# A change to a kernel

A Trainium2 kernel in raw Bass for eight cores. Each change is traced through the code before it is run; then its result is given, and at the end why.

## The inputs

From the reference program:

~~~python
kernel_name = 'mk_xattn_ffn_d2_seqx_r4_23f0f0'
~~~

The reference program's inputs, by name, type and shape, before any split over the cores:

~~~text
x: float32 [2, 1024, 256]
ctx_1024: float32 [2, 64, 256]
L0_xattn_Wq: float32 [256, 512]
L0_xattn_Wk: float32 [256, 512]
L0_xattn_Wv: float32 [256, 512]
L0_xattn_Wo: float32 [512, 256]
L0_xattn_bo: float32 [256]
L0_ffn_W1: float32 [8, 1024, 256]
L0_ffn_b1: float32 [8, 1024]
L0_ffn_W2: float32 [8, 256, 1024]
L0_ffn_b2: float32 [8, 256]
L1_xattn_Wq: float32 [256, 256]
L1_xattn_Wk: float32 [256, 256]
L1_xattn_Wv: float32 [256, 256]
L1_xattn_Wo: float32 [256, 256]
L1_ffn_gamma_x: float32 [256]
L1_ffn_gamma_slot: float32 [256]
L1_ffn_slot_embeds: float32 [8, 128, 256]
L1_ffn_w1: float32 [256, 1024]
L1_ffn_w2: float32 [1024, 256]
~~~

## The kernel

This version passes the check below. Parts that the changes do not touch are left out, as marked.

~~~python
import numpy as np
import concourse.bass as bass
from concourse import mybir
from contextlib import ExitStack
F32 = mybir.dt.float32
F32R = mybir.dt.float32r
ALU = mybir.AluOpType
ACT = mybir.ActivationFunctionType
AXX = mybir.AxisListType.X
CORES = 8
P = 128
BATCH, TOKENS, D = 2, 1024, 256
TILES = TOKENS // P
GROUPS = CORES // BATCH
GT = TOKENS // GROUPS
KT = D // P
KEYS = 64
H0, DH0 = 8, 64
WK = KEYS // GROUPS
H1, DH1 = 16, 16
PAIRS = H1 // 2
PC = 2 * DH1
INTER = 1024
OC = INTER // P
SLOTS = 1024
SM = SLOTS // P
CS = 2 * P
# ... lines 28 to 72 stand in the diff
PAIR_USERS = [(s[0][0], s[1]) for s in STEPS if s[0] == "T" or s[0] == "L" and s[1] != 3 or s[0] == "L_part" and s[2] == 0]
PAIR_OF = {u: ((n + 1) % 3) for n, u in enumerate(PAIR_USERS)}
PAIR_BEFORE = {u: PAIR_USERS[n - 3] if n >= 3 else None for n, u in enumerate(PAIR_USERS)}
PAIR_BANK = (2, 4, 6)
assert [PAIR_OF[u] for u in (("L", 0), ("L", 1), ("L", 2), ("L", 7), ("T", 6), ("T", 7))] == [1, 2, 0, 1, 2, 0]
PACK = {"ident": P, "ctx": KT * P, "pe": KT * KEYS, "mask_k": P, "mask_v": PC, "gx": KT, "gs": KT, "b1": GROUPS * OC}
def build(nc, x, packed, wq0T, wk0, wv0, wo0, bo, fw, fb2, wkv1T, wqo1T, slot, w1, w2, out):
    es = ExitStack()
    with es:
        base = 1152
        KB = 1024
        def place(name, cols, kb, dt=F32):
            return nc.alloc_sbuf_tensor_at(name, [P, cols], dt, offset=base + int(kb * KB))
        def sem(name):
            return es.enter_context(nc.semaphore(name))
# ... lines 88 to 102 left out
        vw_f = place("vw_f", GROUPS * D, 73)
# ... lines 104 to 107 left out
        z0 = place("z0", GROUPS * D, 133)
        z = [place(f"z{i}", D, 199 + i) for i in range(2)]
        z_hi = [place(f"z_hi{i}", D, 201 + i, F32R) for i in range(2)]
        z_lo = [place(f"z_lo{i}", D, 203 + i, F32R) for i in range(2)]
        probs = place("probs", 2 * P, 209)
        pT_hi = place("pT_hi", 2 * P, 210, F32R)
        pT_lo = place("pT_lo", 2 * P, 211, F32R)
# ... lines 115 to 122 stand in the diff
        q_lo = [place(f"q_lo{i}", KT * GT, kb, F32R) for i, kb in enumerate((193, 173))]
        o_hi = place("o_hi", KT * GT, 195, F32R)
        o_lo = place("o_lo", KT * GT, 197, F32R)
        lnx, xT_hi, xT_lo = {}, {}, {}
# ... lines 127 to 131 left out
        wk0s = place("wk0s", KT * 512, 29)
        wv0s = place("wv0s", KT * 512, 33)
        wq0s = place("wq0s", 4 * D, 37)
        wo0s = place("wo0s", 4 * D, 41)
# ... lines 136 to 146 stand in the diff
        slot_s = place("slot_s", SM * D, 183)
        own_l = place("own_l", SM * GT, 214)
        top = place("top", GT, 163)
        diag = place("diag", GT, 164)
# ... lines 151 to 171 left out
        at = 0
# ... lines 173 to 177 left out
        at = 0
# ... lines 179 to 185 left out
        psum = es.enter_context(nc.psum_tensor("psum", [P, 8 * 512], F32))
        bank = [psum[:, i * 512:(i + 1) * 512] for i in range(8)]
# ... lines 188 to 190 left out
        def pair(u):
            b = 0 if u == ("L", 3) else PAIR_BANK[PAIR_OF[u]]
            return psum[:, b * 512:(b + 2) * 512]
        in_pack, in_k0, in_v0, in_q0, in_o0, in_bo, in_b2, in_kv1, in_qo, in_slot = (
# ... lines 195 to 207 stand in the diff
        xT_psum, xT_hid, xT_lod = sem("xT_psum"), sem("xT_hi_done"), sem("xT_lo_done")
        bn_done, st_ready, fl_done, ve_ready, rs_ready, ln_ready = {}, {}, sem("fl_done"), {}, {}, {}
        for ch in "ABCD":
            bn_done[ch] = sem(f"bn_done{ch}")
            st_ready[ch] = sem(f"st_ready{ch}")
            ve_ready[ch] = sem(f"ve_ready{ch}")
            rs_ready[ch] = sem(f"rs_ready{ch}")
            ln_ready[ch] = sem(f"ln_ready{ch}")
        x_ready = {"B": sem("x1_ready"), "C": sem("x2_ready"), "D": sem("x3_ready")}
        xn_hid, xn_lod = sem("xn_hi_done"), sem("xn_lo_done")
        (sc_psum, mx_done, e_in, e_out, sm_done, rc_done, p_ready, pT_psum, pT_hid, pT_lod, a_out, w_used, c_hid, c_lod, z_prod, z_step,
         z_hid, z_lod, b_out) = (sem(n) for n in (
             "sc_psum", "mx_done", "e_in", "e_out", "sm_done", "rc_done", "p_ready", "pT_psum", "pT_hi_done", "pT_lo_done", "a_out",
             "w_used", "c_hi_done", "c_lo_done", "z_prod", "z_step", "z_hi_done", "z_lo_done", "b_out"))
        (q_psum, q_hid, q_lod, s_psum, s_sig, o_part, o_hid, o_lod, c_out) = (sem(n) for n in (
             "q_psum", "q_hi_done", "q_lo_done", "s_psum", "s_sig", "o_part", "o_hi_done", "o_lo_done", "c_out"))
        (l_own, top_done, top_psum, top_neg, diag_done, spread_psum, own_shift, own_exp, sum_step, sum_psum) = (sem(n) for n in (
# ... lines 225 to 228 left out
        (h_psum, g_act, g_hi, g_lo, p_part, pr_hid, pr_lod, e2_hid, e2_lod, y_psum, y_rec, y_ready) = (sem(n) for n in (
# ... lines 230 to 233 left out
        def f(ap):
            return ap.bitcast(F32)
        def split3(outp, lhs, rhs, start, stop):
            nc.tensor.matmul(outp, lhs[0], rhs[1], start=start, stop=False, skip_group_check=True)
            nc.tensor.matmul(outp, lhs[1], rhs[0], start=False, stop=False, skip_group_check=True)
            return nc.tensor.matmul(outp, lhs[0], rhs[0], start=False, stop=stop, skip_group_check=True)
        def both(hi, lo, start, n):
            return hi[:, start:start + n], lo[:, start:start + n]
        def xT_dst(ch, g):
            tiles = (xTD_hi, xTD_lo) if ch == "D" else (xT_hi[ch], xT_lo[ch])
            s = slice(g * GT, (g + 1) * GT) if ch == "D" else slice(0, GT)
# ... lines 245 to 254 stand in the diff
            was = PAIR_BEFORE[u]
            if was is None:
                return
            if was[0] == "L":
# ... lines 259 to 263 left out
        def _(sp):
            def load_w(g, k):
                part = slice(k * 4 * D, (k + 1) * 4 * D)
                if g >= 2:
                    sp.wait_ge(w_used, 4 * (g - 2) + k + 1)
                    sp.wait_ge(z_prod, 4 * (g - 2) + k + 1)
                sp.dma_start(w12r[g % 2][:, part], fw[g, k]).then_inc(in_w[g % 2][k], 16)
            def load_x(g):
                sp.dma_start(xg(g), x[g]).then_inc(in_x[g], 16)
            def load_pack():
                sp.dma_start(pack[:, :], packed).then_inc(in_pack, 16)
            def load_q0():
                sp.dma_start(wq0s[:, :], wq0T).then_inc(in_q0, 16)
            def load_b2():
                sp.wait_ge(consts, 3)
                sp.dma_start(z0[0:1, :], fb2).then_inc(in_b2, 16)
            def load_kv1():
                sp.dma_start(wkv1s[:, :], wkv1T).then_inc(in_kv1, 16)
            def load_qo():
# ... lines 283 to 315 stand in the diff
            sp.wait_ge(c_out, GROUPS)
            sp.dma_start(w1_f[:, :], w1).then_inc(in_ew1, 16)
            ov = out.rearrange("(t p) d -> t p d", p=P)
            for u in range(2):
                sp.wait_ge(y_ready, u + 1)
                sp.dma_start(ov[u, :, :], y[u][:, :]).then_inc(out_done, 16)
            sp.wait_ge(out_done, 32)
        @block.gpsimd
        def _(pool):
            g_ = nc.gpsimd
            g_.memset(ones[:, :], 1.0).then_inc(consts, 1)
            g_.memset(vB[:, :], 0.0).then_inc(consts, 1)
            g_.memset(z0[:, :], 0.0).then_inc(consts, 1)
            g_.memset(sc["mhalf"], -0.5).then_inc(consts, 1)
            pool.wait_ge(consts, 4)
            def bias(g, k):
# ... lines 332 to 339 left out
            def bias_sum(g, i):
# ... lines 341 to 353 left out
            def rstd(ch, g):
# ... lines 355 to 359 left out
            def zsplit(g):
                pool.wait_ge(z_hid, g + 1)
                g_.tensor_tensor(z_lo[g % 2][:, :], z[g % 2][:, :], f(z_hi[g % 2][:, :]), ALU.subtract).then_inc(z_lod, 1)
            def se_scale():
# ... lines 364 to 366 left out
                g_.tensor_tensor(sc["rss"], sc["ss"], sc["mhalf"], ALU.pow).then_inc(slot_rs, 1)
                pool.wait_ge(slot_rs, 2)
                g_.tensor_scalar(sc["rss"], sc["rss"], float(D) ** 0.5, None, ALU.mult).then_inc(slot_rs, 1)
                pool.wait_ge(slot_rs, 3)
                for i in range(2):
                    rows = slot_s[:, i * (4 * D):(i + 1) * (4 * D)].rearrange("p (m n) -> p m n", m=4)
                    g_.tensor_tensor(rows, rows, sc["rss"][:, 4 * i:4 * i + 4].unsqueeze(2).to_broadcast([P, 4, D]), ALU.mult).then_inc(slot_ready, 1)
            def normed(ch, g):
                pool.wait_ge(xn_hid, g + 1)
                part = slice(g * 2 * D, (g + 1) * 2 * D)
                g_.tensor_tensor(xn_lo[:, part], lnx["D"][:, :], f(xn_hi[:, part]), ALU.subtract).then_inc(xn_lod, 1)
            def heads_v():
                pool.wait_ge(vw_hid, 1)
                g_.tensor_tensor(vw_lo[:, :], vw_f[:, :], f(vw_hi[:, :]), ALU.subtract).then_inc(vw_lod, 1)
            def wqo():
                pool.wait_ge(wqo_hid, 1)
                g_.tensor_tensor(wqo_lo[:, :], wqo_f[:, :], f(wqo_hi[:, :]), ALU.subtract).then_inc(wqo_lod, 1)
# ... lines 384 to 393 stand in the diff
                pool.wait_ge(sum_step, 1)
# ... lines 395 to 401 stand in the diff
        @block.scalar
        def _(act):
            a_ = nc.scalar
            for dst, src, there in ((wk0s, wk0, in_k0), (wv0s, wv0, in_v0), (wo0s, wo0, in_o0)):
                act.dma_start(dst[:, :], src).then_inc(there, 16)
            act.dma_start(bo_s[:, :], bo.to_broadcast([P, D])).then_inc(in_bo, 16)
            def copy(dst, src, done):
                a_.activation(dst, src, ACT.Copy).then_inc(done, 1)
            xT_used = {"A": sc_psum, "B": b_out, "C": q_psum}
            def xT(ch, g):
# ... lines 412 to 415 left out
            def keys():
# ... lines 417 to 420 left out
            def heads_k():
# ... lines 422 to 426 left out
            def heads_v():
                act.wait_ge(vwf_done, 2)
                copy(vw_hi[:, :], vw_f[:, :], vw_hid)
            def softmax(g):
                act.wait_ge(e_in, g + 1)
                a_.activation(probs[:, :], probs[:, :], ACT.Exp, scale=DH0 ** -0.5).then_inc(e_out, 1)
            def probsT(g):
# ... lines 434 to 437 left out
            def l1_keys():
                act.wait_ge(kc_made, 1)
                copy(kc_hi[:, :], kc_f[:, :], kc_hid)
            def wqo():
                act.wait_ge(in_qo, 16)
                copy(wqo_hi[:, :], wqo_f[:, :], wqo_hid)
            def csplit(g):
# ... lines 445 to 447 left out
                copy(c_hi[g % 2][:, :], bank[5], c_hid)
            def zsplit(g):
# ... lines 450 to 452 left out
                copy(z_hi[g % 2][:, :], z[g % 2][:, :], z_hid)
            def squares(i):
                act.wait_ge(in_slot, 16)
                for m in range(4 * i, 4 * i + 4):
                    last = a_.activation(sq[:, m * D:(m + 1) * D], slot_s[:, m * D:(m + 1) * D], ACT.Square, accum_out=sc["ss"][:, m:m + 1])
                last.then_inc(slot_sq, 1)
            def se(q):
# ... lines 460 to 482 stand in the diff
                copy(o_hi[:, :], bank[3], o_hid)
            def normed(ch, g):
                act.wait_ge(ln_ready["D"], 2 * g + 2)
                copy(xn_hi[:, g * 2 * D:(g + 1) * 2 * D], lnx["D"][:, :], xn_hid)
            def logits(m):
# ... lines 488 to 490 left out
                a_.activation(ef[m % 3][:, :], pair(("L", m)), ACT.Exp, bias=sc["ncol"][:, m:m + 1],
                              accum_out=sc["zcol"][:, m:m + 1]).then_inc(l_exp, 1)
                copy(own_l[:, m * GT:(m + 1) * GT], pair(("L", m))[:, 0:GT], l_own)
                act.wait_ge(l_rec, m + 1)
                a_.activation(ef[m % 3][:, :], ef[m % 3][:, :], ACT.Copy, scale=sc["rcol"][:, m:m + 1]).then_inc(l_norm, 1)
            def weights_T(m):
# ... lines 497 to 507 left out
            def w2_(i):
                act.wait_ge(in_ew2, 16)
                copy(quarters(w2_hi, i), quarters(w2_f, i), w2_hid)
            def hidden(c, j):
# ... lines 512 to 516 left out
            def expert(c, j):
                if j == 3:
                    act.wait_ge(p_part, 4 * c + 4)
                    copy(quarters(pr_hi, c), bank[0], pr_hid)
            def spread(i):
                act.wait_ge(own_shift, i + 1)
                half = own_l[:, i * 4 * GT:(i + 1) * 4 * GT]
                a_.activation(half, half, ACT.Exp).then_inc(own_exp, 1)
            def own_split(i):
                act.wait_ge(own_exp, i + 1)
                half = slice(i * 4 * GT, (i + 1) * 4 * GT)
# ... lines 528 to 534 stand in the diff
                    steps[name](*which)
                if (name, *which) == ("softmax", GROUPS - 1):
                    a_.activation(sc["warm"][:, 0:1], ones[:, 0:1], ACT.Sigmoid).then_inc(warmed, 1)
                if (name, *which) == ("S_out", 2):
                    a_.activation(sc["warm"][:, 1:2], ones[:, 0:1], ACT.Gelu).then_inc(warmed, 1)
        @block.vector
        def _(dve):
            v_ = nc.vector
            def low(dst, src, hi, done):
                v_.tensor_tensor(dst, src, f(hi), ALU.subtract).then_inc(done, 1)
            def stats(ch, g):
# ... lines 546 to 553 left out
            def aggr(ch, g):
# ... lines 555 to 566 left out
            def normed(ch, g):
# ... lines 568 to 576 left out
            def xT(ch, g):
# ... lines 578 to 582 left out
            def keys():
# ... lines 584 to 586 left out
            def values():
                dve.wait_ge(consts, 2)
                dve.wait_ge(v0_psum, 1)
                for par in range(2):
                    rows = slice(DH0 * par, DH0 * (par + 1))
                    v_.tensor_copy(vB[rows, :].rearrange("p (n r j) -> p n r j", r=2, j=WK)[:, :, par, :],
                                   bank[1][rows, 0:4 * KEYS].rearrange("p (n j) -> p n j", j=WK)).then_inc(vB_done, 1)
            def heads_k():
# ... lines 595 to 602 left out
            def heads_v():
# ... lines 604 to 611 left out
            def scores_max(g):
# ... lines 613 to 616 left out
            def scores(g):
# ... lines 618 to 621 left out
            def softmax_sum(g):
# ... lines 623 to 626 left out
            def softmax_rec(g):
# ... lines 628 to 631 left out
            def softmax(g):
                dve.wait_ge(rc_done, g + 1)
                v_.tensor_tensor(pv, pv, wide(sc["rc"]), ALU.mult).then_inc(p_ready, 1)
            def probsT(g):
                dve.wait_ge(pT_hid, g + 1)
                low(pT_lo[:, :], bank[3][:, 0:2 * P], pT_hi[:, :], pT_lod)
            def attend(g):
                dve.wait_ge(a_out, g + 1)
                residual("B", g, 6)
            def l1_keys():
                dve.wait_ge(l1_psum, 1)
                v_.tensor_tensor(kc_f[:, :].rearrange("p (c h s) -> p c h s", c=KT, h=2),
                                 bank[7][:, 0:KT * KEYS].rearrange("p (c s) -> p c s", c=KT).unsqueeze(2).to_broadcast([P, KT, 2, KEYS]),
                                 packs["mask_k"].rearrange("p (h s) -> p h s", h=2).unsqueeze(1).to_broadcast([P, KT, 2, KEYS]),
                                 ALU.mult).then_inc(kc_made, 1)
                dve.wait_ge(kc_hid, 1)
                low(kc_lo[:, :], kc_f[:, :], kc_hi[:, :], kc_lod)
            def l1_values():
                dve.wait_ge(l1_psum, 2)
                v_.tensor_tensor(vc[:, :].rearrange("p (m n) -> p m n", n=PC), bank[7][:, 0:D].rearrange("p (m n) -> p m n", n=PC),
                                 packs["mask_v"].unsqueeze(1).to_broadcast([P, PAIRS, PC]), ALU.mult).then_inc(vc_made, 1)
            def csplit(g):
                dve.wait_ge(c_hid, g + 1)
                low(c_lo[g % 2][:, :], bank[5], c_hi[g % 2][:, :], c_lod)
            def ffn(g):
                dve.wait_ge(b_out, g + 1)
                residual("C", g, 4)
            def se_scale():
                v_.tensor_tensor(sc["gg"], packs["gx"], packs["gs"], ALU.mult).then_inc(gg_ready, 1)
            def se(q):
# ... lines 662 to 671 stand in the diff
            def val(g, ct):
                dve.wait_ge(o_hid, g + 1)
                low(o_lo[:, :], bank[3], o_hi[:, :], o_lod)
            def proj(g):
                dve.wait_ge(c_out, g + 1)
                residual("D", g, 3)
            def logits(m):
                dve.wait_ge(l_psum, m + 1)
                v_.tensor_reduce(sc["ncol"][:, m:m + 1], pair(("L", m)), AXX, ALU.max, negate=True).then_inc(l_max, 1)
                dve.wait_ge(l_exp, m + 1)
                v_.reciprocal(sc["rcol"][:, m:m + 1], sc["zcol"][:, m:m + 1]).then_inc(l_rec, 1)
            def weights_T(m):
# ... lines 684 to 693 left out
            def hidden(c, j):
# ... lines 695 to 701 left out
            def expert(c, j):
# ... lines 703 to 705 left out
            def own_top():
                dve.wait_ge(l_own, SM)
                v_.tensor_reduce(top[:, :], own_l[:, :].rearrange("p (m n) -> p n m", m=SM), AXX, ALU.max).then_inc(top_done, 1)
            def own_topT():
# ... lines 710 to 712 left out
                for u in range(2):
                    v_.tensor_scalar(diag[:, u * P:(u + 1) * P], ident, sc["nrow"][:, u:u + 1], None, ALU.mult).then_inc(diag_done, 1)
            def spread(i):
                dve.wait_ge(spread_psum, 1)
                half = own_l[:, i * 4 * GT:(i + 1) * 4 * GT].rearrange("p (m n) -> p m n", m=4)
                v_.tensor_tensor(half, half, bank[7][:, 0:GT].unsqueeze(1).to_broadcast([P, 4, GT]), ALU.add).then_inc(own_shift, 1)
            def own_split(i):
                dve.wait_ge(e2_hid, i + 1)
                half = slice(i * 4 * GT, (i + 1) * 4 * GT)
                low(e2T_lo[:, half], own_l[:, half], e2T_hi[:, half], e2_lod)
            def own_sumT():
                dve.wait_ge(sum_psum, 1)
                v_.reciprocal(sc["rrow"], bank[6][:, 0:2]).then_inc(y_rec, 1)
            def finish():
                dve.wait_ge(y_rec, 1)
                for u in range(2):
                    dve.wait_ge(y_psum, u + 1)
                    v_.scalar_tensor_tensor(out=y[u][:, :], in0=y_bank[u][:, 0:D], scalar=sc["rrow"][:, u:u + 1],
# ... lines 731 to 737 stand in the diff
                if name in steps:
                    steps[name](*which)
        @block.tensor
        def _(pe_):
            mm = nc.tensor.matmul
            def xT(ch, g):
# ... lines 744 to 747 left out
                elif n == 1:
# ... lines 749 to 765 left out
            def warm():
# ... lines 767 to 769 left out
            def keys():
# ... lines 771 to 773 left out
            def values():
                pe_.wait_ge(in_v0, 16)
                project_ctx(1, wv0s, v0_psum)
            def heads_k():
                pe_.wait_ge(in_q0, 16)
                pe_.wait_ge(kT0_done, 1)
                for k in range(KT):
                    for h in range(H0):
                        par, i = h % 2, h // 2
                        rows = slice(DH0 * par, DH0 * (par + 1))
# ... lines 784 to 786 left out
            def heads_v():
                pe_.wait_ge(vB_done, 2)
                pe_.wait_ge(in_o0, 16)
                for g in range(GROUPS):
                    if g == 2:
                        pe_.wait_ge(a_lod, 4)
                    for ct in range(4):
                        rows, b = slice(PC * ct, PC * (ct + 1)), (ct * GROUPS + g) * 2 * WK
# ... lines 795 to 798 left out
            def l1_keys():
                pe_.wait_ge(in_kv1, 16)
                pe_.wait_ge(vwf_done, 1)
                for ct in range(KT):
                    for k in range(KT):
                        last = mm(bank[7][:, ct * KEYS:(ct + 1) * KEYS], wkv1s[:, 2 * k * D + ct * P:2 * k * D + (ct + 1) * P], ctx_s[:, k * P:k * P + KEYS],
                                  start=k == 0, stop=k == KT - 1, skip_group_check=True)
                last.then_inc(l1_psum, 1)
            def l1_values():
                pe_.wait_ge(kc_made, 1)
                for k in range(KT):
                    last = mm(bank[7][:, 0:D], ctx_s[:, k * P:(k + 1) * P], wkv1s[:, (2 * k + 1) * D:(2 * k + 2) * D], start=k == 0, stop=k == KT - 1,
                              skip_group_check=True)
                last.then_inc(l1_psum, 1)
            def se(q):
# ... lines 814 to 823 left out
            def scores(g):
# ... lines 825 to 834 left out
            def probsT(g):
# ... lines 836 to 841 left out
            def attend(g):
# ... lines 843 to 850 left out
            def fuse(g, k):
# ... lines 852 to 854 left out
                for c in (2 * k, 2 * k + 1):
                    w1c, w2c = (4 * k + c % 2) * D, (4 * k + 2 + c % 2) * D
                    for m in range(KT):
                        last = mm(bank[5][:, m * D:(m + 1) * D], w12r[g % 2][:, w1c + m * P:w1c + (m + 1) * P],
                                  w12r[g % 2][:, w2c:w2c + D], start=c == 0 and m == 0, stop=c == OC - 1 and m == KT - 1,
                                  skip_group_check=True)
                last.then_inc(w_used, 1)
            def ffn(g):
# ... lines 863 to 869 left out
                for u in range(2):
# ... lines 871 to 874 left out
                    last = mm(o, ones_r[:, :], z_hi[g % 2][:, :], start=False, stop=True, skip_group_check=True)
                last.then_inc(b_out, 1)
            def query(g):
                pe_.wait_ge(xT_lod, XT_TURN["C", g] + 1)
                if g == 0:
                    pe_.wait_ge(wqo_lod, 1)
                    pe_.wait_ge(e_in, GROUPS)
                else:
                    pe_.wait_ge(q_lod, g)
                for ct in range(KT):
                    for k in range(KT):
# ... lines 886 to 916 stand in the diff
                        pe_.wait_ge(pT_lod, GROUPS)
                    else:
                        pe_.wait_ge(x_ready["D"], g)
# ... lines 920 to 926 stand in the diff
                for u in range(2):
                    for ct in range(KT):
                        last = split3(bank[3][:, u * D:(u + 1) * D], both(o_hi, o_lo, ct * GT + u * P, P),
                                      both(wqo_hi, wqo_lo, (2 * ct + 1) * D, D), ct == 0, ct == KT - 1)
                last.then_inc(c_out, 1)
            def logits(m, start, n):
                for k in range(KT):
                    last = split3(pair(("L", m))[:, start:start + n], both(se_hi, se_lo, k * SLOTS + m * P, P),
                                  both(xTD_hi, xTD_lo, k * TOKENS + start, n), k == 0, k == KT - 1)
                return last
            def L_part(m, g):
# ... lines 938 to 940 left out
                if (m, g) == (0, 0):
                    pe_.wait_ge(x_ready["C"], GROUPS)
# ... lines 943 to 953 left out
            def L(m):
# ... lines 955 to 960 left out
            def weights_T(m):
# ... lines 962 to 964 left out
                    last = nc.tensor.transpose(pair(("T", m))[:, t * P:(t + 1) * P], ef[m % 3][:, t * P:(t + 1) * P], ident)
# ... lines 966 to 978 left out
            def hidden(c, j):
# ... lines 980 to 992 left out
            def expert(c, j):
# ... lines 994 to 1004 left out
            def own_topT():
# ... lines 1006 to 1010 left out
            def spread():
                pe_.wait_ge(diag_done, 2)
                mm(bank[7][:, 0:GT], ones[:, :], diag[:, :], start=True, stop=True, skip_group_check=True).then_inc(spread_psum, 1)
            def own_sumT():
# ... lines 1015 to 1018 left out
            def combine(c):
# ... lines 1020 to 1030 left out
            steps = {"warm": warm, "keys": keys, "values": values, "heads_k": heads_k, "heads_v": heads_v, "xT": xT, "l1_keys": l1_keys, "l1_values": l1_values, "se": se, "scores": scores, "probsT": probsT, "attend": attend,
# ... lines 1032 to 1043 left out
def kernel(**inputs):
# ... lines 1045 to 1066 left out
    for core in range(CORES):
# ... lines 1068 to 1087 left out
    outp = nc.dram_tensor("out_0", (GT, D), F32, kind="ExternalOutput").ap()
# ... lines 1089 to 1092 left out
~~~

## The check

Each version is built for the chip and then run in the instruction-level simulator with its race detector on. The run must end, and the outputs must be finite and agree with the reference within bounds. A version can fail by a data race, a semaphore race, a deadlock, NaN or inf, wrong values, a read of memory that it has not written, or a refusal by the build. The simulator fills memory that was never written with NaN and refuses most reads of bytes that still belong to an earlier tile.

## Change 1, to the kernel above

~~~diff
--- before.py
+++ after.py
@@ -28,45 +28,43 @@
 CHUNKS = SLOTS // CS
 LN_EPS, NORM_EPS = 1e-5, 1e-12
 WARM_UP = 12
-STACKED = 2
 WPARTS = 4
 ORDER = """
-warm stats.A.0 rstd.A.0 ld_x.0 ld_pack ld_q0 rstd.A.1 aggr.A.0 normed.A.0 keys_out keys xT_out.A.0 ld_x.1 stats.A.1 xT.A.0
-heads_k bias.0.0 rstd.A.2 bias.0.1 aggr.A.1 heads_k_out ld_w.0.0 ld_x.2 values ld_w.0.1 values_out heads_v_lo ld_x.3 ld_w.0.2
-scores.0 fuse.0.0 bias.0.2 scores_max.0 bias.0.3 scores_out.0 softmax.0 heads_v stats.A.2 bias_sum.0.0 normed.A.1 ld_w.0.3
-aggr.A.2 softmax_sum.0 softmax_rec.0 heads_v_out softmax_out.0 xT.A.1 normed.A.2 xT.A.2 xT_out.A.1 scores.1 bias_sum.0.1
-probsT.0 scores_max.1 scores_out.1 attend.0 ld_slot probsT_out.0 fuse.0.1 ld_b2 scores.2 softmax_sum.1 attend_out.0 stats.B.0
-softmax_rec.1 rstd.A.3 ld_kv1 ld_w.1.2 softmax.1 ld_w.1.0 xT_out.A.2 stats.A.3 aggr.B.0 aggr.A.3 squares.0 softmax_out.1
-probsT.1 fuse.0.2 xT.A.3 zsplit.0 scores_max.2 ld_w.1.1 scores_out.2 rstd.B.0 softmax_sum.2 ld_qo attend.1 ld_w.2.1 se_scale
-bias.1.0 softmax_rec.2 probsT_out.1 normed.A.3 ld_w.1.3 normed.B.0 attend_out.1 xT.B.0 fuse.0.3 scores.3 softmax.2 squares.1
-ld_w.2.2 ld_w.2.3 l1_keys xT_out.A.3 bias.1.1 ffn.0 probsT.2 l1_values softmax_out.2 fuse.1.0 fuse.1.1 se.0 ld_w.2.0
-scores_max.3 xT_out.B.0 csplit.0 l1_keys_out fuse.1.2 ffn_out.0 stats.C.0 bias.1.2 softmax.3 attend.2 fuse.1.3 aggr.C.0 se.1
-scores_out.3 l1_values_out stats.B.1 rstd.C.0 xT.B.1 rstd.B.1 bias.1.3 fuse.2.0 bias_sum.1.0 xT.C.0 fuse.2.1 fuse.2.2
-aggr.B.1 normed.C.0 fuse.2.3 ld_w.3.3 se_out.0 probsT_out.2 bias_sum.1.1 normed.B.1 csplit.1 bias.2.0 probsT.3 ffn.1
-softmax_sum.3 ld_w.3.0 bias.2.1 se.2 attend.3 fuse.3.0 attend_out.2 query.0 xT_out.B.1 fuse.3.1 xT.B.2 softmax_rec.3 fuse.3.2
-stats.B.2 softmax_out.3 aggr.B.2 wqo xT.C.1 zsplit.1 bias.2.2 se.3 ffn.2 rstd.B.2 probsT_out.3 se_out.1 bias.2.3 csplit.2
-ffn_out.1 attend_out.3 wqo_lo query.1 bias_sum.2.0 xT_out.C.0 rstd.C.1 ld_w.3.1 bias_sum.2.1 stats.C.1 ld_w.3.2 aggr.C.1
-normed.B.2 stats.B.3 sig.0.0 se_out.2 sig.0.1 aggr.B.3 xT_out.B.2 query_out.0 zsplit.2 fuse.3.3 bias.3.0 normed.C.1
-xT_out.C.1 sig.0.2 sig.0.3 val.0.0 se_out.3 bias.3.1 val.0.1 ffn_out.2 stats.C.2 aggr.C.2 query_out.1 bias.3.2 xT.B.3
-normed.C.2 xT.C.2 sig_out.0.0 rstd.B.3 sig.1.0 sig_out.0.1 sig_out.0.2 sig.1.1 normed.B.3 proj.0 csplit.3 val.1.0 query.2
-sig_out.0.3 sig.1.2 ffn.3 val_out.0.1 sig.1.3 xT_out.B.3 rstd.C.2 xT_out.C.2 proj_out.0 sig_out.1.0 stats.D.0 bias.3.3
-sig_out.1.1 spread_keys bias_sum.3.0 sig.2.0 bias_sum.3.1 zsplit.3 query_out.2 rstd.D.0 rstd.C.3 aggr.D.0 val.1.1 ffn_out.3
-sig_out.1.2 sig.2.1 sig.2.2 sig.2.3 xT.C.3 proj.1 query.3 sig_out.1.3 sig_out.2.0 stats.C.3 aggr.C.3 val.2.0 val_out.1.1
-normed.C.3 xT.D.0 normed.D.0 sig_out.2.1 val.2.1 sig_out.2.2 xT_out.C.3 sig.3.0 proj_out.1 sig.3.1 sig.3.2 stats.D.1
-normed_out.D.0 aggr.D.1 proj.2 sig_out.2.3 query_out.3 xT_out.D.0 val_out.2.1 normed.D.1 sig.3.3 val.3.0 val.3.1 xT.D.1
-sig_out.3.0 L_part.0.0 proj_out.2 proj.3 sig_out.3.1 stats.D.2 L_part.1.0 rstd.D.1 L_part.0.1 sig_out.3.2 L_part.2.0
-normed_out.D.1 xT.D.2 w2.0 sig_out.3.3 aggr.D.2 val_out.3.1 rstd.D.2 normed.D.2 xT_out.D.1 L_part.1.1 xT.D.3 L_part.0.2
-L_part.0.3 w2.1 proj_out.3 normed_out.D.2 rstd.D.3 stats.D.3 L_part.1.2 aggr.D.3 normed.D.3 L_part.2.1 L_part.2.2 L_part.1.3
-L_part.2.3 xT_out.D.2 xT_out.D.3 L_out.0 T.0 L_out.1 L_out.2 L.3 T_out.0 T.1 L.4 T_out.1 w2.2 normed_out.D.3 L_out.3 L_out.4
-L.5 L_out.5 T_out.2 T.2 T_out.3 S.0 T.3 w2.3 S_out.0 L_out.6 L.6 w1.0 T_out.4 T.4 T.5 S.1 L.7 S.2 T_out.5 hidden.0.0 w1.1
-hidden.0.1 T.6 hidden.0.2 w1.2 w1.3 hidden.0.3 L_out.7 own_top T.7 hidden.1.0 expert.0.0 hidden.1.1 own_topT expert.0.1
-expert.0.2 spread hidden.1.2 hidden_out.0.0 hidden_out.0.1 S_out.1 hidden_out.0.2 hidden.1.3 expert.0.3 S_out.2
-hidden_out.0.3 T_out.6 hidden.2.0 hidden_out.1.0 S.3 expert.1.0 expert.1.1 own_sumT own_topT_out combine.0 T_out.7
-hidden_out.1.1 hidden_out.1.2 expert.1.2 hidden.2.1 spread_out.0 hidden.2.2 spread_out.1 expert.1.3 expert_out.0.3
-own_split.0 hidden.2.3 S_out.3 hidden.3.0 own_split.1 hidden_out.1.3 hidden_out.2.0 hidden_out.2.1 expert_out.1.3
-hidden_out.2.2 expert.2.0 expert.2.1 expert.2.2 hidden_out.2.3 hidden_out.3.0 hidden_out.3.1 expert_out.2.3 combine.1
-hidden.3.1 hidden_out.3.2 expert.2.3 hidden.3.2 hidden_out.3.3 expert_out.3.3 own_sumT_out finish hidden.3.3 expert.3.0
-expert.3.1 expert.3.2 expert.3.3 own_sum combine.2 combine.3
+ld_pack ld_q0 ld_x.0 ld_w.0.0 ld_x.1 ld_w.0.1 ld_w.0.2 ld_w.0.3 ld_x.2 ld_x.3 ld_b2 ld_kv1 ld_w.1.0 ld_w.1.1 ld_w.1.2 ld_w.1.3
+ld_qo ld_slot warm keys keys_out stats.A.0 aggr.A.0 rstd.A.0 values normed.A.0 fuse.0.0 ld_w.2.0 heads_k values_out stats.A.1
+aggr.A.1 heads_k_out bias.0.0 fuse.0.1 ld_w.2.1 xT.A.0 xT_out.A.0 rstd.A.1 heads_v normed.A.1 scores.0 heads_v_out
+scores_max.0 bias.0.1 fuse.0.2 ld_w.2.2 bias.0.2 scores_out.0 bias.0.3 bias_sum.0.0 bias_sum.0.1 stats.A.2 xT.A.1 fuse.0.3
+ld_w.2.3 aggr.A.2 stats.A.3 softmax.0 softmax_sum.0 xT_out.A.1 softmax_rec.0 heads_v_lo rstd.A.2 zsplit.0 l1_keys
+softmax_out.0 probsT.0 csplit.0 scores.1 probsT_out.0 wqo attend.0 fuse.1.0 ld_w.3.0 normed.A.2 scores_max.1 scores_out.1
+fuse.1.1 ld_w.3.1 attend_out.0 softmax.1 xT.A.2 aggr.A.3 bias.1.0 bias.1.1 bias.1.2 bias.1.3 stats.B.0 aggr.B.0 squares.0
+softmax_sum.1 l1_keys_out softmax_rec.1 softmax_out.1 xT_out.A.2 fuse.1.2 ld_w.3.2 squares.1 probsT.1 scores.2 rstd.A.3
+rstd.B.0 normed.B.0 probsT_out.1 xT.B.0 scores_max.2 scores_out.2 softmax.2 normed.A.3 softmax_sum.2 attend.1 fuse.1.3
+ld_w.3.3 xT_out.B.0 attend_out.1 stats.B.1 wqo_lo se_scale xT.A.3 softmax_rec.2 xT_out.A.3 ffn.0 aggr.B.1 bias_sum.1.0
+rstd.B.1 l1_values ffn_out.0 scores.3 csplit.1 softmax_out.2 stats.C.0 probsT.2 l1_values_out probsT_out.2 fuse.2.0
+scores_max.3 se.0 aggr.C.0 scores_out.3 softmax.3 normed.B.1 attend.2 rstd.C.0 normed.C.0 softmax_sum.3 xT.C.0 softmax_rec.3
+attend_out.2 xT_out.C.0 softmax_out.3 se_out.0 bias_sum.1.1 bias.2.0 xT.B.1 query.0 probsT.3 zsplit.1 xT_out.B.1 se.1 bias.2.1
+se_out.1 stats.B.2 bias.2.2 ffn.1 ffn_out.1 se.2 query_out.0 bias.2.3 bias_sum.2.0 stats.C.1 probsT_out.3 fuse.2.1 fuse.2.2
+aggr.C.1 rstd.C.1 aggr.B.2 rstd.B.2 fuse.2.3 se_out.2 normed.C.1 xT.C.1 normed.B.2 bias_sum.2.1 attend.3 xT_out.C.1 se.3
+attend_out.3 xT.B.2 query.1 csplit.2 se_out.3 bias.3.0 xT_out.B.2 sig.0.0 fuse.3.0 stats.B.3 zsplit.2 ffn.2 sig_out.0.0
+query_out.1 ffn_out.2 aggr.B.3 stats.C.2 aggr.C.2 bias.3.1 bias.3.2 bias.3.3 fuse.3.1 sig_out.0.1 sig.0.1 sig_out.0.2 fuse.3.2
+sig_out.0.3 val.0.0 rstd.C.2 normed.C.2 rstd.B.3 xT.C.2 sig.1.0 normed.B.3 xT_out.C.2 val.0.1 bias_sum.3.0 fuse.3.3 xT.B.3
+sig_out.1.0 val_out.0.1 xT_out.B.3 proj.0 proj_out.0 csplit.3 bias_sum.3.1 query.2 stats.D.0 zsplit.3 sig_out.1.1 sig.1.1
+ffn.3 sig_out.1.2 aggr.D.0 query_out.2 val.1.0 sig_out.1.3 sig.2.0 rstd.D.0 ffn_out.3 sig_out.2.0 stats.C.3 aggr.C.3 rstd.C.3
+normed.D.0 val.1.1 normed.C.3 sig_out.2.1 normed_out.D.0 val_out.1.1 sig.2.1 sig_out.2.2 sig_out.2.3 xT.C.3 xT.D.0 xT_out.C.3
+proj.1 query.3 proj_out.1 val.2.0 w2.0 xT_out.D.0 stats.D.1 w2.1 query_out.3 aggr.D.1 val.2.1 val_out.2.1 rstd.D.1 w2.2
+normed.D.1 sig.3.0 sig_out.3.0 normed_out.D.1 sig_out.3.1 proj.2 sig.3.1 sig_out.3.2 proj_out.2 sig_out.3.3 stats.D.2 aggr.D.2
+rstd.D.2 val.3.0 val.3.1 xT.D.1 val_out.3.1 xT_out.D.1 normed.D.2 normed_out.D.2 proj.3 xT.D.2 L_part.0.0 proj_out.3 stats.D.3
+L_part.1.0 aggr.D.3 L_part.0.1 rstd.D.3 xT_out.D.2 L_part.2.0 normed.D.3 normed_out.D.3 xT.D.3 L_part.1.1 xT_out.D.3
+L_part.0.2 L_part.0.3 L_part.1.2 L_part.2.1 L_part.2.2 L_part.1.3 L_out.0 L_part.2.3 T.0 L_out.1 L_out.2 L.3 T_out.0 T.1
+T_out.1 L_out.3 L.4 L_out.4 L.5 T.2 L_out.5 S.0 T_out.2 T.3 T_out.3 w1.0 w1.1 S_out.0 L.6 T.4 L_out.6 T_out.4 w1.2 w1.3 S.1
+T.5 T_out.5 L.7 S_out.1 L_out.7 T.6 own_top T_out.6 S.2 hidden.0.0 hidden_out.0.0 own_topT T.7 T_out.7 hidden.0.1
+hidden_out.0.1 hidden.0.2 hidden_out.0.2 hidden.0.3 own_topT_out S_out.2 S.3 spread w2.3 expert.0.0 expert.0.1 hidden_out.0.3
+hidden.1.0 spread_out.0 spread_out.1 hidden_out.1.0 hidden.1.1 expert.0.2 expert.0.3 hidden_out.1.1 expert_out.0.3 own_sum
+hidden.1.2 hidden_out.1.2 hidden.1.3 hidden_out.1.3 expert.1.0 expert.1.1 expert.1.2 expert.1.3 hidden.2.0 expert_out.1.3
+S_out.3 hidden_out.2.0 hidden.2.1 hidden_out.2.1 hidden.2.2 hidden_out.2.2 hidden.2.3 own_split.0 hidden_out.2.3 expert.2.0
+expert.2.1 hidden.3.0 hidden_out.3.0 expert.2.2 expert.2.3 own_split.1 hidden.3.1 hidden_out.3.1 own_sumT expert_out.2.3
+hidden.3.2 hidden_out.3.2 hidden.3.3 expert.3.0 own_sumT_out expert.3.1 expert.3.2 hidden_out.3.3 expert.3.3 combine.0
+expert_out.3.3 combine.1 combine.2 combine.3 finish
 """
 STEPS = [tuple(int(part) if part.isdigit() else part for part in word.split(".")) for word in ORDER.split()]
 XT_TURN = {s[1:]: n for n, s in enumerate(s for s in STEPS if s[0] == "xT")}
@@ -115,8 +113,6 @@
         wqo_hi = place("wqo_hi", 2 * KT * D, 109, F32R)
         wqo_lo = place("wqo_lo", 2 * KT * D, 113, F32R)
         wqo_f = place("wqo_f", 2 * KT * D, 113)
-        kw = place("kw", PAIRS * P, 141, F32R)
-        q_stack = [place(f"q_stack{i}", PAIRS * GT, 145 + 8 * i, F32R) for i in range(2)]
         vc = place("vc", PAIRS * PC, 161)
         sig = [place(f"sig{i}", 2 * GT, 163 + 2 * i) for i in range(4)]
         q_hi = [place(f"q_hi{i}", KT * GT, kb, F32R) for i, kb in enumerate((191, 171))]
@@ -136,11 +132,9 @@
         wkv1s = place("wkv1s", KT * 2 * D, 45)
         kT0 = place("kT0", 4 * KEYS, 49)
         vB = place("vB", 2 * 4 * KEYS, 50)
-        kc_hi = place("kc_hi", KT * P, 137, F32R)
-        kc_lo = place("kc_lo", KT * P, 138, F32R)
-        kc_f = place("kc_f", KT * P, 138)
-        kz_hi = place("kz_hi", PAIRS * P, 179, F32R)
-        kz_lo = place("kz_lo", PAIRS * P, 175, F32R)
+        kc_hi = place("kc_hi", KT * P, 141, F32R)
+        kc_lo = place("kc_lo", KT * P, 142, F32R)
+        kc_f = place("kc_f", KT * P, 142)
         hcT = place("hcT", KT * KEYS, 139)
         bo_s = place("bo_s", D, 140)
         sq = place("sq", SM * D, 153)
@@ -195,13 +189,12 @@
             sem(n) for n in ("in_pack", "in_k0", "in_v0", "in_q0", "in_o0", "in_bo", "in_b2", "in_kv1", "in_qo", "in_slot"))
         in_x = [sem(f"in_x{i}") for i in range(GROUPS)]
         in_w = [[sem(f"in_w{i}_{k}") for k in range(WPARTS)] for i in range(2)]
-        q_in = [[sem(f"q_in{i}_{k}") for k in range(2)] for i in range(2)]
-        kw_in, in_ew1, in_ew2, out_done = (sem(n) for n in ("kw_in", "in_ew1", "in_ew2", "out_done"))
+        in_ew1, in_ew2, out_done = (sem(n) for n in ("in_ew1", "in_ew2", "out_done"))
         (consts, ones_done, hc_ready, k0_psum, v0_psum, kT0_done, vB_done, bo_done, a_psum, a_hid, a_lod, vw_psum, vwf_done,
-         vw_hid, vw_lod, l1_psum, kc_made, kc_hid, kc_lod, kz_zero, kz_done, vc_made, wqo_hid, wqo_lod) = (sem(n) for n in (
+         vw_hid, vw_lod, l1_psum, kc_made, kc_hid, kc_lod, vc_made, wqo_hid, wqo_lod) = (sem(n) for n in (
              "consts", "ones_done", "hc_ready", "k0_psum", "v0_psum", "kT0_done", "vB_done", "bo_done", "a_psum", "a_hi_done",
              "a_lo_done", "vw_psum", "vwf_done", "vw_hi_done", "vw_lo_done", "l1_psum", "kc_made", "kc_hi_done",
-             "kc_lo_done", "kz_zero", "kz_done", "vc_made", "wqo_hi_done", "wqo_lo_done"))
+             "kc_lo_done", "vc_made", "wqo_hi_done", "wqo_lo_done"))
         slot_sq, slot_rs, slot_ready, gg_ready, se_psum, se_hid, se_lod = (sem(n) for n in (
             "slot_sq", "slot_rs", "slot_ready", "gg_ready", "se_psum", "se_hi_done", "se_lo_done"))
         w1_hid, w1_lod, w2_hid, w2_lod, warmed = (sem(n) for n in ("w1_hi_done", "w1_lo_done", "w2_hi_done", "w2_lo_done", "warmed"))
@@ -245,10 +238,6 @@
             return [t[:, :].rearrange("p (k n) -> p k n", k=KT)[:, :, s] for t in tiles]
         def xT_bank(ch, g):
             return bank[XT_TURN[ch, g] % 2]
-        def kc_rows(t, i):
-            return t[PC * i:PC * (i + 1), :].rearrange("p (c n) -> p c n", c=KT)
-        def kz_rows(t, i):
-            return t[PC * i:PC * (i + 1), :].rearrange("p (c i n) -> p c i n", c=KT, i=4)[:, :, i, :]
         def quarters(t, q):
             return t[:, q * 512:(q + 1) * 512]
         def wait_pair(eng, u):
@@ -283,33 +272,12 @@
                 sp.dma_start(wqo_f[:, :], wqo1T).then_inc(in_qo, 16)
             def load_slot():
                 sp.dma_start(slot_s[:, :], slot).then_inc(in_slot, 16)
-            def l1_keys():
-                sp.wait_ge(kc_hid, 1)
-                sp.wait_ge(kc_lod, 1)
-                for i in range(4):
-                    for s, src in enumerate((kc_hi, kc_hi, kc_lo)):
-                        sp.dma_start(f(kw[PC * s:PC * (s + 1), :]).rearrange("p (c i n) -> p c i n", c=KT, i=4)[:, :, i, :],
-                                     f(src[PC * i:PC * (i + 1), :]).rearrange("p (c n) -> p c n", c=KT)).then_inc(kw_in, 16)
-            def query(g):
-                if g >= STACKED:
-                    return
-                sp.wait_ge(q_lod, g + 1)
-                if g == 1:
-                    sp.wait_ge(slot_sq, 2)
-                if g >= 2:
-                    sp.wait_ge(s_psum, 4 * (g - 1))
-                for i in range(4):
-                    for s, src in enumerate((q_lo[g % 2], q_hi[g % 2], q_hi[g % 2])):
-                        sp.dma_start(f(q_stack[g % 2][PC * s:PC * (s + 1), :]).rearrange("p (c i n) -> p c i n", c=KT, i=4)[:, :, i, :],
-                                     f(src[PC * i:PC * (i + 1), :]).rearrange("p (c n) -> p c n", c=KT)).then_inc(q_in[g % 2][i // 2], 16)
-            steps = {"ld_pack": load_pack, "ld_q0": load_q0, "ld_x": load_x, "ld_w": load_w, "ld_b2": load_b2, "ld_kv1": load_kv1, "ld_qo": load_qo, "ld_slot": load_slot,
-                     "l1_keys_out": l1_keys, "query_out": query}
+            steps = {"ld_pack": load_pack, "ld_q0": load_q0, "ld_x": load_x, "ld_w": load_w, "ld_b2": load_b2, "ld_kv1": load_kv1, "ld_qo": load_qo, "ld_slot": load_slot}
             for name, *which in STEPS:
                 if name in steps:
                     steps[name](*which)
             sp.wait_ge(se_lod, 4)
-            sp.wait_ge(kz_done, 8)
-            sp.wait_ge(kw_in, 12 * 16)
+            sp.wait_ge(l1_psum, 2)
             sp.wait_ge(z_step, 4 * GROUPS)
             sp.wait_ge(b_out, GROUPS)
             sp.dma_start(w2_f[:, :], w2).then_inc(in_ew2, 16)
@@ -384,10 +352,6 @@
             def w2_(i):
                 pool.wait_ge(w2_hid, i + 1)
                 g_.tensor_tensor(quarters(w2_lo, i), quarters(w2_f, i), f(quarters(w2_hi, i)), ALU.subtract).then_inc(w2_lod, 1)
-            def spread_keys():
-                pool.wait_ge(sc_psum, GROUPS)
-                for t in (kz_hi, kz_lo):
-                    g_.memset(f(t[:, :]), 0.0).then_inc(kz_zero, 1)
             def own_sum():
                 pool.wait_ge(own_exp, 2)
                 g_.tensor_tensor(part_sum[:, :], own_l[:, 0:4 * GT], own_l[:, 4 * GT:8 * GT], ALU.add).then_inc(sum_step, 1)
@@ -395,7 +359,7 @@
                 g_.tensor_tensor(part_sum[:, 0:2 * GT], part_sum[:, 0:2 * GT], part_sum[:, 2 * GT:4 * GT], ALU.add).then_inc(sum_step, 1)
                 pool.wait_ge(sum_step, 2)
                 g_.tensor_tensor(part_sum[:, 0:GT], part_sum[:, 0:GT], part_sum[:, GT:2 * GT], ALU.add).then_inc(sum_step, 1)
-            steps = {"heads_v_lo": heads_v, "wqo_lo": wqo, "spread_keys": spread_keys, "own_sum": own_sum, "bias": bias, "bias_sum": bias_sum, "rstd": rstd, "zsplit": zsplit, "se_scale": se_scale, "normed_out": normed, "w2": w2_}
+            steps = {"heads_v_lo": heads_v, "wqo_lo": wqo, "own_sum": own_sum, "bias": bias, "bias_sum": bias_sum, "rstd": rstd, "zsplit": zsplit, "se_scale": se_scale, "normed_out": normed, "w2": w2_}
             for name, *which in STEPS:
                 if name in steps:
                     steps[name](*which)
@@ -460,23 +424,16 @@
                 act.wait_ge(gg_ready, 1)
                 act.wait_ge(se_psum, q + 1)
                 a_.activation(quarters(se_hi, q), bank[7], ACT.Copy, scale=sc["gg"][:, q // 2:q // 2 + 1]).then_inc(se_hid, 1)
-            def spread_keys():
-                act.wait_ge(kz_zero, 2)
-                for i in range(4):
-                    copy(kz_rows(kz_hi, i), kc_rows(kc_hi, i), kz_done)
             def query(g):
                 act.wait_ge(q_psum, g + 1)
-                if g >= 2 + STACKED:
+                if g >= 2:
                     act.wait_ge(s_psum, 4 * (g - 1))
-                elif g >= 2:
-                    for half in range(2):
-                        act.wait_ge(q_in[g % 2][half], 6 * 16 * (g // 2))
                 copy(q_hi[g % 2][:, :], bank[2], q_hid)
             def sig_(g, j):
                 n = 4 * g + j
                 act.wait_ge(s_psum, n + 1)
                 if g >= 1:
-                    act.wait_ge(o_part, 2 * g - 1 + j // 2)
+                    act.wait_ge(o_part, 2 * g)
                 a_.activation(sig[j][:, :], bank[6 + j % 2], ACT.Sigmoid, scale=DH1 ** -0.5).then_inc(s_sig, 1)
             def val(g, ct):
                 act.wait_ge(o_part, 2 * g + 2)
@@ -528,7 +485,7 @@
                 copy(e2T_hi[:, half], own_l[:, half], e2_hid)
             steps = {"keys_out": keys, "heads_k_out": heads_k, "heads_v_out": heads_v, "squares": squares,
                      "xT_out": xT, "softmax": softmax, "probsT_out": probsT, "l1_keys_out": l1_keys, "wqo": wqo, "csplit": csplit, "zsplit": zsplit,
-                     "se_out": se, "spread_keys": spread_keys, "query_out": query, "sig_out": sig_, "val_out": val, "normed_out": normed, "L_out": logits,
+                     "se_out": se, "query_out": query, "sig_out": sig_, "val_out": val, "normed_out": normed, "L_out": logits,
                      "T_out": weights_T, "S_out": slots, "w1": w1_, "w2": w2_, "hidden_out": hidden, "expert_out": expert, "spread_out": spread, "own_split": own_split}
             for name, *which in STEPS:
                 if name in steps:
@@ -662,10 +619,6 @@
                 dve.wait_ge(se_hid, q + 1)
                 v_.scalar_tensor_tensor(out=quarters(se_lo, q), in0=bank[7], scalar=sc["gg"][:, q // 2:q // 2 + 1],
                                         in1=f(quarters(se_hi, q)), op0=ALU.mult, op1=ALU.subtract).then_inc(se_lod, 1)
-            def spread_keys():
-                dve.wait_ge(kz_zero, 2)
-                for i in range(4):
-                    v_.tensor_copy(kz_rows(kz_lo, i), kc_rows(kc_lo, i)).then_inc(kz_done, 1)
             def query(g):
                 dve.wait_ge(q_hid, g + 1)
                 low(q_lo[g % 2][:, :], bank[2], q_hi[g % 2][:, :], q_lod)
@@ -731,7 +684,7 @@
                                             in1=xs[:, u * D:(u + 1) * D], op0=ALU.mult, op1=ALU.add).then_inc(y_ready, 1)
             steps = {"keys": keys, "values_out": values, "heads_k_out": heads_k, "heads_v_out": heads_v, "stats": stats, "aggr": aggr, "normed": normed, "xT_out": xT, "scores_max": scores_max, "scores_out": scores, "softmax_sum": softmax_sum, "softmax_rec": softmax_rec, "softmax_out": softmax, "probsT_out": probsT, "attend_out": attend,
                      "l1_keys_out": l1_keys, "l1_values_out": l1_values, "csplit": csplit, "ffn_out": ffn, "se_scale": se_scale, "se_out": se,
-                     "spread_keys": spread_keys, "query_out": query, "val_out": val, "proj_out": proj, "L_out": logits, "T_out": weights_T,
+                     "query_out": query, "val_out": val, "proj_out": proj, "L_out": logits, "T_out": weights_T,
                      "S_out": slots, "w1": w1_, "hidden_out": hidden, "expert_out": expert, "own_top": own_top, "own_topT_out": own_topT, "spread_out": spread, "own_split": own_split,
                      "own_sumT_out": own_sumT, "finish": finish}
             for name, *which in STEPS:
@@ -886,31 +839,24 @@
                         last = split3(bank[2][:, ct * GT:(ct + 1) * GT], both(wqo_hi, wqo_lo, 2 * k * D + ct * P, P),
                                       tokens("C", k), k == 0, k == KT - 1)
                 last.then_inc(q_psum, 1)
-            def sig_(g, j):
-                n = 4 * g + j
-                if g >= STACKED:
-                    pe_.wait_ge(q_lod, g + 1)
-                    pe_.wait_ge(kz_done, 8)
-                elif j < 2:
-                    pe_.wait_ge(q_in[g % 2][j], 6 * 16 * (g // 2 + 1))
-                if n == 0:
-                    pe_.wait_ge(kw_in, 12 * 16)
+            def sig_(g, half):
+                pe_.wait_ge(q_lod, g + 1)
+                if g == 0 and half == 0:
+                    pe_.wait_ge(kc_lod, 1)
                     pe_.wait_ge(x_ready["B"], GROUPS)
-                elif n == 1:
                     pe_.wait_ge(se_lod, 4)
                 else:
-                    pe_.wait_ge(s_sig, n - 1)
-                for i in range(2):
-                    m = 2 * j + i
-                    if g >= STACKED:
-                        last = split3(bank[6 + j % 2][:, i * GT:(i + 1) * GT], both(kz_hi, kz_lo, m * P, P),
-                                      both(q_hi[g % 2], q_lo[g % 2], m // 4 * GT, GT), True, True)
-                        continue
-                    last = mm(bank[6 + j % 2][:, i * GT:(i + 1) * GT], kw[0:3 * PC, m * P:(m + 1) * P],
-                              q_stack[g % 2][0:3 * PC, m * GT:(m + 1) * GT], start=True, stop=True, skip_group_check=True)
-                last.then_inc(s_psum, 1)
+                    pe_.wait_ge(s_sig, 4 * g + 2 * half)
+                for ct in range(KT):
+                    for n, (keys, q) in enumerate(((kc_hi, q_lo), (kc_lo, q_hi), (kc_hi, q_hi))):
+                        for i in range(2):
+                            rows = slice(PC * (2 * half + i), PC * (2 * half + i + 1))
+                            last = mm(bank[6 + i][:, ct * GT:(ct + 1) * GT], keys[rows, ct * P:(ct + 1) * P],
+                                      q[g % 2][rows, ct * GT:(ct + 1) * GT], start=n == 0, stop=n == 2, skip_group_check=True)
+                            if ct == KT - 1 and n == 2:
+                                last.then_inc(s_psum, 1)
             def val(g, ct):
-                pe_.wait_ge(s_sig, 4 * g + 2 * ct + 2)
+                pe_.wait_ge(s_sig, 4 * g + 4)
                 if ct == 0:
                     if g == 0:
                         pe_.wait_ge(vc_made, 1)
@@ -920,7 +866,7 @@
                 for i in range(4):
                     m = 4 * ct + i
                     last = mm(bank[3][PC * i:PC * (i + 1), ct * GT:(ct + 1) * GT], vc[:, m * PC:(m + 1) * PC],
-                              sig[m // 2][:, m % 2 * GT:(m % 2 + 1) * GT], start=True, stop=True, skip_group_check=True)
+                              sig[i][:, ct * GT:(ct + 1) * GT], start=True, stop=True, skip_group_check=True)
                 last.then_inc(o_part, 1)
             def proj(g):
                 pe_.wait_ge(o_lod, g + 1)
~~~

### Trace

**Step 1. Hunks in order.**
- `ORDER` is replaced and `STACKED` goes. There are now two `sig` steps per group, no `spread_keys`, and no `l1_keys_out` or `query_out` on SP.
- `kw` and `q_stack` are removed.
- `kc_hi`, `kc_lo` and `kc_f` move from 137/138/138 KB to 141/142/142. `kz_hi` and `kz_lo` are removed.
- Semaphores `q_in`, `kw_in`, `kz_zero` and `kz_done` go, along with helpers `kc_rows` and `kz_rows`.
- SP loses its stacking DMAs. Before the `w2_f` load, `l1_psum` 2 replaces `kz_done` 8 and `kw_in` 192.
- Pool, ACT and DVE lose `spread_keys`.
- ACT `query` waits `s_psum` 4(g-1) from g=2. `sig_` waits `o_part` 2g.
- PE `sig_(g, half)` multiplies 32-row slices into banks 6 and 7. `val` waits `s_sig` 4g+4 and reads `sig[i]` at column block ct.

**Step 2. Does the new product compute the same scores?** `kc_f` has columns (c, h, s), so block ct holds 128 key columns for the two heads of a pair. Rows 32r to 32r+31 of block ct belong to pair 4·ct+r.
- half 0: i=0 uses rows 0-31 into bank 6, and i=1 uses rows 32-63 into bank 7.
- half 1: rows 64-95 go to bank 6 and rows 96-127 to bank 7.
- Columns ct·256 to ct·256+255 hold ct, so a bank's 512 columns hold pairs r and 4+r.

ACT's `sig_out` j reads `bank[6 + j % 2]` with j = 2·half+i = r into `sig[r]`. `val` takes m = 4·ct+i from `sig[i][:, ct * GT:(ct + 1) * GT]`: pair 5 is ct=1, i=1, which is `sig[1]`, second half. The three terms are hi·lo, lo·hi and hi·hi, as in `split3`. The mapping is exact.

**Step 3. Do the PSUM flags and row tiles hold?** Within one bank, ct=0 runs n=0,1,2 to its end before ct=1 starts. The start at ct=1 clears the bits of the whole 2 KiB bank, but ct=0 needs no further accumulation, and the clear leaves data alone.

The i=0 and i=1 matmuls run in different row tiles. The Trainium skill's PSUM page forbids two row tiles writing one bank at once; here each has its own bank. Across halves bank 6 passes from row 0 to row 64, and `pe_.wait_ge(s_sig, 4 * g + 2 * half)` stands between them. Operand starts 0/32/64/96 agree between keys and q, and 256 columns fit.

**Step 4. Counts for `s_psum`.** The increment sits at ct=1, n=2, once per i. Sig.0.0 gives 1 and 2, sig.0.1 gives 3 and 4, sig.2.0 gives 9 and 10, sig.3.1 gives 15 and 16. ACT waits 4g+j+1, which matches per bank. Matmuls complete in program order, so the first increment does mean that bank 6 is finished.

**Step 5. First sig: are banks 6 and 7 and the keys ready?** Bank 6 was read by `residual("B", g, 6)`; `x_ready["B"]` at 4 closes that. Bank 7 was read by ACT and DVE in `se`; DVE's last read follows `se_hid`, and `se_lod` 4 closes both. `kc_lod` 1 follows `kc_hid` on DVE, so both key parts are written. `q_lod` g+1 follows `q_hid`.

**Step 6. Reuse of sig, q and bank 3.**
- `sig[j]`: group g overwrites after `o_part` 2g, which is both vals of g-1. For g=1 that is 2. The old half-wise wait would be too weak with the new layout; it was raised.
- `q_hi[0]` at g=2 waits `s_psum` 4, covering all six-term reads of group 0. At g=3 it waits 8. `q_lo` follows `q_hid` on DVE.
- Bank 3: `val` at g≥1 still waits `x_ready["D"]` g.
- `val` needs all four sig tiles for each ct, hence 4g+4.

**Step 7. Could the new order deadlock around sig?**
- sig.0.1 needs `s_sig` 2: sig_out.0.0 and 0.1 precede it.
- sig_out.1.0 needs `o_part` 2: val.0.1 precedes it.
- val.1.0 needs `s_sig` 8, yet sig_out.1.3 is listed after it. On ACT only sig_out.1.2 and query_out.2 come before; those need sig.1.1 and query.2, both already ahead on PE. So ACT gets there.
- sig_out.2.0 needs `o_part` 4 while val.1.1 is listed later. PE has no step between sig.2.0 and val.1.1, and val.1.1 needs only `s_sig` 8. It proceeds.
- sig.3.0 needs `q_lod` 4 (query_out.3 earlier); sig_out.3.0 needs val.2.1 (earlier); val.3.0 needs proj_out.2 (earlier).

**Step 8. Other orderings.** xT and xT_out both run A0 A1 A2 B0 A3 C0 B1 C1 B2 C2 B3 C3 D0 D1 D2 D3, so `XT_TURN` counts agree. xT_out.C.1 needs `q_psum` 1 by its `xT_used` entry, and query.0 is ahead. query.0 needs `e_in` 4 and `wqo_lod`: scores_out.3 and wqo_lo are ahead.

Pair users are L0 L1 L2 T0 T1 L4 L5 T2 T3 L6 T4 T5 L7 T6 T7. The assert gives L0=1, L1=2, L2=0, L7=1, T6=2, T7=0, as demanded. The earlier drains T_out.0 before L.5, T_out.4 before T.6 and T_out.5 before T.7 are listed ahead. Before spread, T_out.6 precedes own_topT_out on DVE, so `diag_done` orders bank 7 after it.

SP: ld_w.2.k needs fuse.0.k and bias.0.k, neither waiting on a later SP load. ACT w2.0 needs the `w2_f` load, whose ffn.3, bias_sum.3.1, se and l1 producers are all ahead.

**Step 9. Space and removed waits.** `bo_s` spans 140-141 and each kc tile is 256·4 = 1024 bytes, so 141-143, inside the removed `kw`. `kc_f` and `kc_lo` stay aliased, as before. The places of `w2_f`, `w2_hi` and the other late tiles are left out. The old waits `kz_done` and `kw_in` guarded readers of the old 137-139 range, which the keys have left, along with readers of the removed stacks. Whether some late tile covers 141-143 cannot be read; w2.0 now runs before sig.3.0, so this is the open point. No visible line still uses a removed name.

**Step 10. Forecast.** Nothing printed fails. The riskiest new access is the pair of row tiles in banks 6 and 7, reused across halves; `pe_.wait_ge(s_sig, 4 * g + 2 * half)` closes it. A hidden overlap at 141-143 KB is the leading doubt. The version is expected to pass.

Verdict before the run: it passes the check (chance of passing: 83 in 100).

### Result

The version passed the check. It also gave the right result on a Trainium2 chip.

## Why change 1 passed

A near version failed with a data race:

~~~text
PsumBankConflict: PSUM bank conflict (core 0): PE WRITE(psum) and the earlier PE WRITE(psum) both use PSUM bank 6, partitions 0-31, and nothing orders them: the earlier instruction is PE instruction #303 and engine PE is only synchronized with PE instructions through #282. PSUM collision: two Tensor Engine matmuls from different row tiles (stationary operands at SBUF partitions 0 and 32, tiling mode 32x128) write the same PSUM bank quadrant (partitions 0-127 and 0-127) without ordering. The PE array runs different row tiles of one tiling mode concurrently; on trn2 this is NRT error 1004 (PSUM_COLLISION) at 4 or more fp32 columns per matmul and silently wrong sums at 1-2 columns.
[cut]
~~~

From that version to this one (the hunks that bear on the fault; 3 others are left out):

~~~diff
--- before.py
+++ after.py
@@ -840,24 +840,22 @@
                                       tokens("C", k), k == 0, k == KT - 1)
                 last.then_inc(q_psum, 1)
-            def sig_(g, j):
-                turn = 4 * g + j
+            def sig_(g, half):
                 pe_.wait_ge(q_lod, g + 1)
-                if turn == 0:
+                if g == 0 and half == 0:
                     pe_.wait_ge(kc_lod, 1)
                     pe_.wait_ge(x_ready["B"], GROUPS)
-                elif turn == 1:
                     pe_.wait_ge(se_lod, 4)
                 else:
-                    pe_.wait_ge(s_sig, turn - 1)
-                for n, (keys, q) in enumerate(((kc_hi, q_lo), (kc_lo, q_hi), (kc_hi, q_hi))):
-                    for i in range(2):
-                        m = 2 * j + i
-                        rows = slice(PC * (m % 4), PC * (m % 4 + 1))
-                        last = mm(bank[6 + j % 2][:, i * GT:(i + 1) * GT], keys[rows, m // 4 * P:(m // 4 + 1) * P],
-                                  q[g % 2][rows, m // 4 * GT:(m // 4 + 1) * GT], start=n == 0,
-                                  stop=n == 2, skip_group_check=True)
-                last.then_inc(s_psum, 1)
+                    pe_.wait_ge(s_sig, 4 * g + 2 * half)
+                for ct in range(KT):
+                    for n, (keys, q) in enumerate(((kc_hi, q_lo), (kc_lo, q_hi), (kc_hi, q_hi))):
+                        for i in range(2):
+                            rows = slice(PC * (2 * half + i), PC * (2 * half + i + 1))
+                            last = mm(bank[6 + i][:, ct * GT:(ct + 1) * GT], keys[rows, ct * P:(ct + 1) * P],
+                                      q[g % 2][rows, ct * GT:(ct + 1) * GT], start=n == 0, stop=n == 2, skip_group_check=True)
+                            if ct == KT - 1 and n == 2:
+                                last.then_inc(s_psum, 1)
             def val(g, ct):
-                pe_.wait_ge(s_sig, 4 * g + 2 * ct + 2)
+                pe_.wait_ge(s_sig, 4 * g + 4)
                 if ct == 0:
                     if g == 0:
~~~

The risky place is PE's `sig_`: its matmuls now contract 32-row slices of the keys, so the stationary operands start at partitions 0, 32, 64 and 96, in different row tiles. The PSUM skill page and the message give the rule: two TensorE matmuls from different row tiles of one tiling mode may not write one bank quadrant unordered, and queue order is not enough.

The passing version binds row tile to bank. `mm(bank[6 + i][:, ct * GT:(ct + 1) * GT], keys[rows, ct * P:(ct + 1) * P],` with `rows = slice(PC * (2 * half + i), PC * (2 * half + i + 1))` puts rows 0 and 64 in bank 6 and rows 32 and 96 in bank 7. When the row tile of a bank changes, `pe_.wait_ge(s_sig, 4 * g + 2 * half)` makes ACT's reads of the earlier results come first.

The near version wrote `bank[6 + j % 2][:, i * GT:(i + 1) * GT]` with `rows = slice(PC * (m % 4), PC * (m % 4 + 1))`. At j=0 its i=0 and i=1 matmuls used rows 0 and 32, both into bank 6, with no wait between them: the pair of start partitions the message names, likely at that step. Separate columns did not help, since the rule is per bank quadrant.

The trace in hindsight. Steps 3 and 4 decided it: each row tile has its own bank within a half, and the wait covers the handover in bank 6, likewise bank 7.

Step 6's "all six-term reads of group 0" is loosely worded but not false: each `s_psum` count closes 2 ct × 3 terms = 6 matmuls, group 0 issues 2 halves × 2 ct × 3 terms × 2 rows = 24, and `s_psum` 4 covers them all.

Step 8, "xT and xT_out both run A0 A1 A2 B0 A3 C0", holds when recounted, as does step 7's run of the sig waits.

Step 8's unprinted waits and step 9's late tile placements rested on left-out lines. The pass settles the doubt about 141-143 KB in the simulator; the separate chip run gave the right result.

To carry over. When a matmul is cut to 32-row slices of its contraction, list the stationary start partition and the PSUM bank of each matmul, and require a different bank, a completed-work wait or an explicit drain wherever two row tiles of one tiling mode would share a bank quadrant.
